# A change to a kernel

A Trainium2 kernel in raw Bass. Each change is traced through the code before it is run; then its result is given, and at the end why.

## The inputs

The reference program's inputs, by name, type and shape:

~~~text
L0_attn_x: float32 [16, 1024, 512]
L0_attn_Wq: float32 [512, 512]
L0_attn_bq: float32 [512]
L0_attn_Wk: float32 [512, 512]
L0_attn_bk: float32 [512]
L0_attn_Wv: float32 [512, 512]
L0_attn_bv: float32 [512]
L0_attn_Wo: float32 [512, 512]
L0_attn_bo: float32 [512]
L0_ffn_gate_w: float32 [8, 512]
L0_ffn_w1: float32 [8, 512, 512]
L0_ffn_b1: float32 [8, 512]
L0_ffn_w2: float32 [8, 512, 512]
L0_ffn_b2: float32 [8, 512]
~~~

## The kernel

This version passes the check below. Parts that the changes do not touch are left out, as marked.

~~~python
from contextlib import ExitStack
import numpy as np
import concourse.bass as bass
import concourse.mybir as mybir
F32 = mybir.dt.float32
F32R = mybir.dt.float32r
I32 = mybir.dt.int32
ALU = mybir.AluOpType
ACT = mybir.ActivationFunctionType
AXX = mybir.AxisListType.X
P = 128
HEADS, HD = 16, 32
D = HEADS * HD
KD = D // P
HPG = P // HD
TPB = 4
BT = TPB * P
E = 8
EH = E // 2
DH = D // 2
HW = DH + EH
LN_EPS = 1e-5
# ... lines 23 to 55 stand in the diff
ALL = ("attn", "proj", "turn")
class Step:
    def __init__(self, i, off, parts, base):
        self.i, self.off, self.parts, self.base = i, off, parts, base
    def has(self, part):
        return part in self.parts
    def lin(self, k, off, c=0):
        return self.i * (2 * k) + (k * off + c)
# ... lines 64 to 70 left out
    def claimed(self, u):
        return self.use(u) + CREDIT
    def freed(self, u):
        return self.use(u) + (1 + CREDIT)
    def filled(self, u):
        return self.use(u) + 1
def banks_of(*kinds):
    return sorted({BANK[u] for u in USES if u[0] in kinds})
class Sem:
    def __init__(self, handle, credit=0):
        self.handle, self.credit = handle, credit
    def at(self, n):
        n = n + self.credit
        assert not isinstance(n, int) or n > 0, "a wait that holds from the start"
        return n
CHOOSE_STEPS, SHIFTED = 20, 2
def attention(nc, ctx, io, n_blocks, keepers, capacity):
# ... lines 88 to 90 left out
    def sb(name, shape, dt=F32):
        return ctx.enter_context(nc.sbuf_tensor(name, shape, dt))[:]
    def ps(name, shape):
        return ctx.enter_context(nc.psum_tensor(name, shape, F32))[:]
    def sem(name, credit=0):
        return Sem(ctx.enter_context(nc.semaphore(name)), credit)
    w_q = [sb(f"wq_{h}", [P, KD, D], F32R) for h in ("hi", "lo")]
    w_k = [sb(f"wk_{h}", [P, KD, D], F32R) for h in ("hi", "lo")]
    w_v = [sb(f"wv_{h}", [P, KD, 2, HW], F32R) for h in ("hi", "lo")]
    w_o = [sb(f"wo_{h}", [P, KD, 2, HW], F32R) for h in ("hi", "lo")]
    x_in = sb("x_in", [P, TPB, D])
# ... lines 102 to 119 stand in the diff
    den = sb("den", [P, BT // 2])
    rden_high = sb("rden_high", [P, BT // 2], F32R)
    rden = sb("rden", [P, BT // 2], F32R)
    lo_rows = sb("lo_rows", [P, 1])
    causal = sb("causal", [P, P])
    diag_blocks = sb("diag_blocks", [P, P])
    head_cols = sb("head_cols", [P, 2, HD])
# ... lines 127 to 146 left out
    gate_o = sb("gate_o", [P, TPB, E])
    order = sb("order", [P, E])
    count = sb("count", [P, 2, E])
    z_a = sb("z_a", [P, TPB, E])
# ... lines 151 to 157 stand in the diff
        ap = ap if len(ap.shape) == 3 else ap.unsqueeze(2)
        return ap.to_broadcast([ap.shape[0], ap.shape[1], n])
    def repeat(ap, n):
        return ap.unsqueeze(1).to_broadcast([ap.shape[0], n, ap.shape[1]])
# ... lines 162 to 168 stand in the diff
    col_load, row_load, ident_set, const_set = (sem("col_load"), sem("row_load"), sem("ident_set"),
                                                sem("const_set"))
    bias_set, high_split, gate_sums, gate_split = (sem("bias_set"), sem("high_split"), sem("gate_sums"),
                                                   sem("gate_split"))
# ... lines 173 to 194 left out
    def split_high(act, name):
        act.wait_ge(w_load[name].handle, 16)
        stage, parts = weights(name)
        act.activation(parts[0], stage, ACT.Copy).then_inc(high_split.handle, 1)
    def split_low(dve, name):
        dve.wait_ge(high_split.handle, SPLITS.index(name) + 1)
        stage, parts = weights(name)
        dve.tensor_tensor(parts[1], stage, parts[0].bitcast(F32), ALU.subtract).then_inc(ready[name].handle, 1)
# ... lines 203 to 227 left out
    def sum_gates(pe):
# ... lines 229 to 236 left out
        for m, g in enumerate((gw, gw_bo)):
            for f in range(KD):
                mm = pe.matmul(kv_ps[:, 0, m * E:(m + 1) * E], ones, g[:, f, :],
# ... lines 240 to 247 left out
    def set_constants(pool):
# ... lines 249 to 270 left out
        for s in range(2):
            v = spread_f[:, s].rearrange("p g (j e) -> p g j e", j=HPG)
            for h in range(2):
                base = -(2 * HPG * s + HPG * h)
                link(pool.affine_select(out=v, in_=v, compare_op=ALU.not_equal, fill=1.0, base=base,
                                        pattern=[[-HD, KD], [-1, HPG], [0, HD]], channel_multiplier=1))
            link(pool.affine_select(out=low[:, s], in_=low[:, s], compare_op=ALU.not_equal, fill=-1.0,
                                    base=base, pattern=[[-HD, KD], [-1, HPG]], channel_multiplier=1))
        for e in range(E):
            link(pool.memset(order[:, e:e + 1], float(E - e)))
        assert n[0] == CONSTS
        pool.wait_ge(row_load.handle, ROWS)
    full = [sem(f"ring_full{k}") for k in range(NBANK)]
# ... lines 284 to 299 stand in the diff
    gx_link, gx_done, z_link, z_done = sem("gx_link"), sem("gx_done", CREDIT), sem("z_link"), sem("z_done", CREDIT)
    waited = {e.engine: sem(f"waited_{n}") for n, e in enumerate((nc.sync, nc.vector, nc.gpsimd))}
    def give(eng, *sems):
        for s in sems:
            eng.sem_inc(s.handle, s.credit)
    loops = (n_blocks - 2) // 2
    base_m1 = per_bank(("turn",))
    base_0 = [a + b for a, b in zip(base_m1, per_bank(("proj", "turn")))]
    def base_at(t):
        return [a + b * t for a, b in zip(base_0, per_bank(ALL))]
    def run(eng, body, after_first=lambda: None):
# ... lines 311 to 316 left out
        t = n_blocks - 2
        body(Step(0, t, ("attn", "proj"), base_at(t)))
        body(Step(0, t + 1, ("attn",), [a + b for a, b in zip(base_at(t), per_bank(("attn", "proj")))]))
    def kv_before(st, c):
# ... lines 321 to 330 stand in the diff
        return st.off % 2 == 1 and c == TPB - 1
    def phi_index(kind, g):
        return 2 * g + (kind == "K")
    chosen, exp_done, counted = sem("chosen"), sem("exp_done"), sem("counted")
# ... lines 335 to 340 left out
    def exponential(act, m):
        a, b = PARTS[m]
        act.wait_ge(chosen.handle, m * CHOOSE_STEPS + SHIFTED)
# ... lines 344 to 346 left out
    def _(sp):
        def load_x(st):
            a = st.off + 2
            if a > 0:
                for k in banks_of("X"):
                    sp.wait_ge(free[k].handle, free[k].at(st.before(k)))
# ... lines 353 to 371 stand in the diff
                sp.sem_inc(waited[sp.engine].handle, 1)
                sp.wait_ge(x1_stat.handle, x1_stat.at(st.lin(TPB, off, c - 1)))
                sp.sem_inc(waited[sp.engine].handle, 1)
            sp.dma_start(res[:, c % 2, :], x_t[st.lin(TPB, off, c), :, :]
                         ).then_inc(res_load[c % 2].handle, 16)
        def store(st, c):
            u = ("O", (c, 1))
            sp.wait_ge(free[BANK[u]].handle, st.freed(u))
            sp.sem_inc(waited[sp.engine].handle, 1)
            sp.dma_start(out_t[st.lin(TPB, st.off, c), :, :], res[:, c % 2, :]
                         ).then_inc(stored[c % 2].handle, 16)
        def body(st):
            t = st.off
            if not st.has("attn"):
# ... lines 386 to 402 stand in the diff
                    load_res(st, *nxt)
                if st.has("proj") or last:
                    store(st, c)
        give(sp, *stored)
        run(sp, body, lambda: load_weights(sp))
        for s in stored:
            sp.wait_ge(s.handle, s.at(n_blocks * TPB // 2 * 16))
            sp.sem_inc(waited[sp.engine].handle, 1)
    @block.tensor
    def _(pe):
        def turn(st, c):
            u = ("X", c)
            pe.wait_ge(free[BANK[u]].handle, st.claimed(u))
            bank = ring[:, BANK[u]]
            pe.wait_ge(x_normed.handle, x_normed.at(st.lin(TPB, st.off + 2, c + 1)))
            for k in range(KD):
                mm = pe.transpose(bank[:, k * P:(k + 1) * P], x_in[:, c, k * P:(k + 1) * P], ident)
            mm.then_inc(full[BANK[u]].handle, 1)
        def project(st, kind, g):
            u = (kind, g)
            w = w_q if kind == "Q" else w_k
            pe.wait_ge(free[BANK[u]].handle, st.claimed(u))
            bank = ring[:, BANK[u]]
            n = 0
            for k in range(KD):
                for a, b in ((0, 0), (0, 1), (1, 0)):
                    mm = pe.matmul(bank, w[a][:, k, g * P:(g + 1) * P], xt[b][:, k, :],
                                   start=n == 0, stop=n == 3 * KD - 1)
                    n += 1
            mm.then_inc(full[BANK[u]].handle, 1)
        def two_halves(st, kind, c, rows, w):
            for h in range(2):
                u = (kind, (c, h))
                pe.wait_ge(free[BANK[u]].handle, st.claimed(u))
                bank = ring[:, BANK[u]]
                n = 0
                for k in range(KD):
                    for a, b in ((0, 0), (0, 1), (1, 0)):
                        mm = pe.matmul(bank[:, 0:HW], rows[a](k), w[b][:, k, h, :],
                                       start=n == 0, stop=n == 3 * KD - 1)
                        n += 1
                mm.then_inc(full[BANK[u]].handle, 1)
        def chunk(st, c, m):
            for kind, j in CHUNKS[c, m]:
                if j == 0 and not st.has("attn"):
                    name = f"w{kind.lower()}_t"
                    pe.wait_ge(ready[name].handle, ready[name].at(READY[name]))
                if kind != "V":
                    project(st, kind, j)
                else:
                    two_halves(st, "V", j, [lambda k, h=h: xt[h][:, k, j * P:(j + 1) * P] for h in range(2)], w_v)
        def denominators(st):
            u = ("DEN", 0)
            pe.wait_ge(free[BANK[u]].handle, st.claimed(u))
            bank = ring[:, BANK[u]]
            pe.wait_ge(prod.handle, prod.at(st.lin(KD, st.off + 1, KD)))
            for g in range(KD):
                for s in range(2):
                    mm = pe.matmul(bank[g * HD:(g + 1) * HD, 0:BT // 2], head_cols[:, s],
# ... lines 462 to 471 stand in the diff
                for s in range(2):
# ... lines 473 to 489 stand in the diff
            bank = ring[:, BANK[u]]
            for g in range(KD):
# ... lines 492 to 499 stand in the diff
            if first_tile(st, c):
                return
            pe.wait_ge(kv_masked.handle, kv_masked.at(kv_before(st, c)))
# ... lines 503 to 517 stand in the diff
            pe.wait_ge(free[BANK[("T", c)]].handle, st.freed(("T", c)))
            for g in range(KD):
                mm = pe.matmul(kv_ps[:, g], k_tok[:, g * P:(g + 1) * P], v_tok[:, c, g * P:(g + 1) * P],
                               start=first_tile(st, c) and g == 0, stop=g == KD - 1, skip_group_check=True)
            mm.then_inc(kv_done.handle, 1)
        def body(st):
            attn, proj, turns = (st.has(p) for p in ALL)
# ... lines 525 to 528 left out
            for c in range(TPB):
                last = c == TPB - 1
# ... lines 531 to 534 left out
                if last and turns:
                    turn(st, 0)
                if c == 1 and not attn:
                    sum_gates(pe)
                if proj:
                    if c == 0:
                        for k in banks_of("X"):
                            pe.wait_ge(free[k].handle, free[k].at(st.before(k)))
# ... lines 543 to 569 stand in the diff
                    turn(st, 3)
                if not proj and not last:
                    start_tile(st, c + 1)
# ... lines 573 to 579 stand in the diff
        for m in range(2):
            mm = pe.matmul(ring[:, 0, 0:E], ones, count[:, m], start=m == 0, stop=m == 1)
        mm.then_inc(counted.handle, 1)
    @block.scalar
    def _(act):
        def relu_exp(st, kind, g):
            u, m = (kind, g), kind == "K"
            act.wait_ge(full[BANK[u]].handle, st.filled(u))
            bank = ring[:, BANK[u]]
            if g:
                act.wait_ge(free[BANK[(kind, g - 1)]].handle, st.freed((kind, g - 1)))
            else:
                for k in banks_of(kind):
                    act.wait_ge(free[k].handle, free[k].at(st.before(k)))
# ... lines 594 to 597 left out
        def turn_hi(st, c):
            act.wait_ge(full[BANK[("X", c)]].handle, st.filled(("X", c)))
            bank = ring[:, BANK[("X", c)]]
            act.activation(xt[0][:, :, c * P:(c + 1) * P], bank.rearrange("p (k t) -> p k t", k=KD),
                                       ACT.Copy).then_inc(xt_hi.handle, 1)
        def chunk(st, c, m):
# ... lines 604 to 627 stand in the diff
                for c in range(TPB):
                    turn_hi(st, c)
                return
            for c in range(TPB):
                last = c == TPB - 1
                if last and proj:
                    u = ("DEN", 0)
                    act.wait_ge(full[BANK[u]].handle, st.filled(u))
                    act.activation(den, ring[:, BANK[u], 0:BT // 2], ACT.Copy,
                                   bias=DEN_EPS).then_inc(free[BANK[u]].handle, 1)
                if attn:
# ... lines 639 to 668 stand in the diff
                    turn_hi(st, 3)
        def split_first():
            split_high(act, "wk_t")
            act.wait_ge(bias_set.handle, BIASES)
        load_biases(act)
        split_high(act, "wq_t")
        run(act, body, split_first)
# ... lines 676 to 685 stand in the diff
                dve.tensor_tensor(kv_diag, kv_ps, repeat(diag_blocks, KD), ALU.mult).then_inc(kv_masked.handle, 1)
        def phi(st, kind, g):
            u, m = (kind, g), kind == "K"
            dve.wait_ge(full[BANK[u]].handle, st.filled(u))
            bank = ring[:, BANK[u]]
            dve.wait_ge(phi_exp.handle, phi_exp.at(st.lin(2 * KD, st.off + 1, phi_index(kind, g) + 1)))
            par = (st.off + 1) % 2
            out = k_t[:, par, g] if m else q_raw[:, g]
            dve.scalar_tensor_tensor(out, bank, bias[:, m, g:g + 1], e_tmp[:, m], ALU.add, ALU.max).then_inc(free[BANK[u]].handle, 1)
        def key_sums(st, g):
# ... lines 696 to 698 left out
            dve.wait_ge(free[BANK[("K", g)]].handle, st.freed(("K", g)))
            start = 0.0 if par == 0 else k_carry[:, g:g + 1]
            dve.tensor_tensor_scan(k_sum[:, g], out, out, start, ALU.add, ALU.max).then_inc(k_scan.handle, 1)
            dve.wait_ge(k_scan.handle, k_scan.at(n))
            dve.tensor_copy(k_carry[:, g:g + 1], k_sum[:, g, BT - 1:BT]).then_inc(k_carried.handle, 1)
        def values(st, c):
            for h in range(2):
                u = ("V", (c, h))
                dve.wait_ge(full[BANK[u]].handle, st.filled(u))
                bank = ring[:, BANK[u]]
                dve.tensor_tensor(v_tok[:, c, h * DH:(h + 1) * DH], bank[:, 0:DH],
                                  bv_row[:, h * DH:(h + 1) * DH], ALU.add)
                dve.tensor_copy(gate_x[:, (st.off + 1) % 2, c, h * EH:(h + 1) * EH], bank[:, DH:HW]).then_inc(free[BANK[u]].handle, 1)
        def chunk(st, c, m):
            for kind, j in CHUNKS[c, m]:
                values(st, j) if kind == "V" else phi(st, kind, j)
        def chunk_sums(st, c, m):
# ... lines 716 to 723 stand in the diff
                dve.tensor_tensor(q_div[:, g], bank, q_raw[:, g], ALU.mult).then_inc(free[BANK[u]].handle, 1)
        def turn_lo(st, c):
            u = ("X", c)
            dve.wait_ge(full[BANK[u]].handle, st.filled(u))
            bank = ring[:, BANK[u]].rearrange("p (k t) -> p k t", k=KD)
            dve.wait_ge(xt_hi.handle, xt_hi.at(st.lin(TPB, st.off + 2, c + 1)))
            t = slice(c * P, (c + 1) * P)
            dve.tensor_tensor(xt[1][:, :, t], bank, xt[0].bitcast(F32)[:, :, t], ALU.subtract).then_inc(free[BANK[u]].handle, 1)
        def moments(st, tiles):
            a = st.off + 2
            for c in tiles:
                dve.wait_ge(x_load[c].handle, x_load[c].at(st.lin(16, a, 16)))
                dve.bn_stats(stats[:, c], x_in[:, c]).then_inc(x_stat.handle, 1)
            if tiles[0] == 0:
                dve.wait_ge(gx_done.handle, gx_done.at(st.lin(1, a - 1)))
            for c in tiles:
                dve.wait_ge(x_stat.handle, x_stat.at(st.lin(TPB, a, c + 1)))
                dve.sem_inc(waited[dve.engine].handle, 1)
                dve.bn_aggr(mv0[:, a % 2, c], stats[:, c]).then_inc(x_aggr.handle, 1)
        def normalise(st, c):
# ... lines 744 to 746 left out
            dve.tensor_scalar(x_in[:, c], x_in[:, c], mv0[:, a % 2, c, 0:1],
                                             rstd0[:, a % 2, c:c + 1], ALU.subtract, ALU.mult).then_inc(x_normed.handle, 1)
        def residual(st, c):
            if c == 0:
                dve.wait_ge(z_done.handle, z_done.at(st.lin(1, st.off)))
            dve.wait_ge(res_bias.handle, res_bias.at(st.lin(TPB, st.off, c + 1)))
            for h in range(2):
                u = ("O", (c, h))
                dve.wait_ge(full[BANK[u]].handle, st.filled(u))
# ... lines 756 to 758 left out
                dve.tensor_tensor(gate_o[:, c, h * EH:(h + 1) * EH], bank[:, DH:HW],
                                             g_bo[:, h * EH:(h + 1) * EH], ALU.add).then_inc(free[BANK[u]].handle, 1)
# ... lines 761 to 765 left out
        def choose(m, steps):
# ... lines 767 to 806 left out
            if 11 in steps:
                dve.tensor_tensor(left, left, z, ALU.add).then_inc(chosen.handle, 1)
# ... lines 809 to 815 left out
            if 14 in steps:
                dve.tensor_tensor(key, eq, order_wide, ALU.mult).then_inc(chosen.handle, 1)
# ... lines 818 to 824 left out
            if 17 in steps:
                dve.tensor_tensor(picked, picked, eq, ALU.add).then_inc(chosen.handle, 1)
                dve.wait_ge(chosen.handle, n + 18)
            if 18 in steps:
                dve.tensor_tensor(z, z, picked, ALU.mult).then_inc(chosen.handle, 1)
                dve.wait_ge(chosen.handle, n + 19)
            if 19 in steps:
                dve.tensor_reduce(count[:, m], picked.rearrange("p t e -> p e t"), AXX, ALU.add).then_inc(chosen.handle, 1)
                dve.wait_ge(chosen.handle, n + 20)
        def body(st):
            attn, proj, turns = (st.has(p) for p in ALL)
            if not attn:
                moments(st, range(TPB))
            if not attn and not proj:
                for c in range(TPB):
                    normalise(st, c)
                for c in range(TPB):
                    turn_lo(st, c)
# ... lines 843 to 854 stand in the diff
                    split_low(dve, "wv_t")
                    split_gates(dve, "wv_t", gw.rearrange("p k (h e) -> p (k h) e", h=2), 0)
                if c == 2 and not attn:
                    split_low(dve, "wo_t")
                    set_gates(dve)
# ... lines 860 to 895 stand in the diff
                if c == 2 and turns:
                    for a in range(TPB):
                        normalise(st, a)
                if last and turns:
# ... lines 900 to 907 stand in the diff
                if attn:
                    residual(st, c)
                if not proj:
                    choose(0, range(SHIFTED + 5 * c + 1 + 2 * (not last), SHIFTED + 5 * c + 3 + 2 * (not last)))
        def set_first():
            set_biases(dve)
            split_low(dve, "wq_t")
# ... lines 915 to 921 stand in the diff
        dve.wait_ge(counted.handle, counted.at(1))
        dve.tensor_scalar(keep, ring[:, 0, 0:E], float(capacity), None, ALU.is_le).then_inc(chosen.handle, 1)
        dve.wait_ge(chosen.handle, chosen.at(2 * CHOOSE_STEPS + 1))
        dve.tensor_reduce(any_kept, keep, AXX, ALU.max)
    @block.gpsimd
    def _(pool):
        def rstds(st):
            a = st.off + 2
            pool.wait_ge(x_aggr.handle, x_aggr.at(st.lin(TPB, a, TPB)))
            pool.sem_inc(waited[pool.engine].handle, 1)
            pool.tensor_scalar(var0[:, a % 2], mv0[:, a % 2, :, 1], LN_EPS, None, ALU.add).then_inc(x_var.handle, 1)
            pool.wait_ge(x_var.handle, x_var.at(st.lin(1, a, 1)))
            pool.tensor_tensor(rstd0[:, a % 2], var0[:, a % 2], neg_half, ALU.pow).then_inc(x_rstd.handle, 1)
        def products(st, g):
            pool.wait_ge(k_carried.handle, k_carried.at(st.lin(KD, st.off + 1, g + 1)))
            pool.tensor_tensor(k_sum[:, g], k_sum[:, g], q_raw[:, g], ALU.mult).then_inc(prod.handle, 1)
        def linked(s, st, off, per):
            n = [0]
            def link(ins):
                n[0] += 1
                ins.then_inc(s.handle, 1)
                pool.wait_ge(s.handle, s.at(st.lin(per, off, n[0])))
            return link
        def gate_in(st):
            b = (st.off + 1) % 2
            link = linked(gx_link, st, st.off + 1, 3)
            pool.wait_ge(free[BANK[("V", (TPB - 1, 1))]].handle, st.freed(("V", (TPB - 1, 1))))
            pool.wait_ge(free[BANK[("V", (TPB - 1, 0))]].handle, st.freed(("V", (TPB - 1, 0))))
# ... lines 950 to 952 left out
            pool.tensor_tensor(gate_x[:, b], gate_x[:, b], z_a, ALU.add).then_inc(gx_done.handle, 1)
        def logits(st):
            b = st.off % 2
            link = linked(z_link, st, st.off, 6)
            pool.wait_ge(free[BANK[("O", (TPB - 1, 1))]].handle, st.freed(("O", (TPB - 1, 1))))
            pool.wait_ge(x1_aggr.handle, x1_aggr.at(st.lin(TPB, st.off, TPB)))
            pool.wait_ge(gx_done.handle, gx_done.at(st.lin(1, st.off, 1)))
            pool.sem_inc(waited[pool.engine].handle, 1)
# ... lines 961 to 963 left out
            link(pool.tensor_tensor(z_b, gate_x[:, b], z_b, ALU.subtract))
            link(pool.tensor_tensor(z_b, z_b, gate_o, ALU.add))
            tiles = st.lin(TPB, st.off)
            link(pool.tensor_tensor(z_all[:, bass.ds(tiles, TPB), :], z_b, over(rstd1, E), ALU.mult))
            pool.tensor_copy(keepers["moments"][:, bass.ds(tiles, TPB), 0:1], mv1[:, :, 0:1]).then_inc(z_done.handle, 1)
            pool.tensor_copy(keepers["moments"][:, bass.ds(tiles, TPB), 1:2], rstd1.unsqueeze(2))
        def chunk(st, c, m):
# ... lines 971 to 994 stand in the diff
                rstds(st)
                return
            for c in range(TPB):
# ... lines 998 to 1004 stand in the diff
                if c == 1 and turns:
# ... lines 1006 to 1012 stand in the diff
                    gate_in(st)
                if last and attn:
# ... lines 1015 to 1022 stand in the diff
def experts(nc, io, n_blocks, keepers):
    wts, keep, any_kept, moments, ident = (keepers[n] for n in ("z_all", "keep", "any_kept", "moments", "ident"))
    out_b = io["out"].rearrange("(n c p) d -> n p c d", c=TPB, p=P)
    with ExitStack() as ctx:
        def sb(name, shape, dt=F32):
            return ctx.enter_context(nc.sbuf_tensor(name, shape, dt))[:]
        def sem(name, credit=0):
            return Sem(ctx.enter_context(nc.semaphore(name)), credit)
# ... lines 1031 to 1041 left out
        pt = ctx.enter_context(nc.psum_tensor("e_pt", [P, TPB, 512], F32))[:]
        ph = ctx.enter_context(nc.psum_tensor("e_ph", [P, 2, 512], F32))[:]
        py = ctx.enter_context(nc.psum_tensor("e_py", [P, 2, 512], F32))[:]
        x1_load, w_load = sem("e_x1_load"), [sem(f"e_w_load{n}") for n in range(2)]
        copied, normed = sem("e_copied"), sem("e_normed")
        turned, turned_out = sem("e_turned"), sem("e_turned_out", CREDIT)
        h_full, h_out = sem("e_h_full"), sem("e_h_out", CREDIT)
        y_full, y_bias, y_added = sem("e_y_full"), sem("e_y_bias"), sem("e_y_added", 2 * TPB)
        out_store, passed = sem("e_out_store", 16), {e.engine: sem(f"e_passed{n}") for n, e in
                                                     enumerate((nc.sync, nc.vector))}
        def give(eng, *sems):
            for s in sems:
                eng.sem_inc(s.handle, s.credit)
# ... lines 1055 to 1091 left out
        def _(dve):
            def body(i):
# ... lines 1094 to 1104 left out
                def add(n, uses, e, idx):
# ... lines 1106 to 1120 left out
        def _(pe):
            def body(i):
                for c in range(TPB):
# ... lines 1124 to 1126 left out
                    for k in range(KD):
                        mm = pe.transpose(pt[:, c, k * P:(k + 1) * P], norm[:, c, k * P:(k + 1) * P], ident)
                    mm.then_inc(turned.handle, 1)
                def expert(n, uses, e, idx):
                    for g in range(KD):
# ... lines 1132 to 1135 left out
                        for k in range(KD):
                            mm = pe.matmul(ph[:, g % 2], w1[:, n, k, g * P:(g + 1) * P], xt[:, k],
# ... lines 1138 to 1140 left out
                    for c in range(TPB):
                        pe.wait_ge(y_added.handle, y_added.at(idx * TPB + c - 1))
                        for g in range(KD):
                            mm = pe.matmul(py[:, c % 2], hid[:, g, c * P:(c + 1) * P], w2[:, n, g],
# ... lines 1145 to 1162 left out
def program(nc, io, n_tok):
    n_tiles = n_tok // P
    with ExitStack() as keep:
        def sb(name, shape, dt=F32):
            return keep.enter_context(nc.sbuf_tensor(name, shape, dt))[:]
# ... lines 1168 to 1194 left out
~~~

## The check

Each version is built for the chip and then run in the instruction-level simulator with its race detector on. The run must end, and the outputs must be finite and agree with the reference within bounds. A version can fail by a data race, a semaphore race, a deadlock, NaN or inf, wrong values, a read of memory that it has not written, or a refusal by the build. The simulator fills memory that was never written with NaN and refuses most reads of bytes that still belong to an earlier tile. The race detector takes semaphore waits and drains, with what follows from them, as order. Queue order serves between TensorE's matmuls and transposes, except in the row-tile case below; on another engine it does not order a compute instruction's write after an earlier compute instruction's read, whatever the distance. It also counts as data races, when nothing orders them, two engines on one PSUM bank and 32-partition quadrant, reads included; two matmuls from different row tiles of one tiling mode into one bank and quadrant; and two Pool instructions in which different Q7 cores both read or both write the same 16 partitions, the cores being counted from each operand's start partition. A wait on an engine's compute instruction covers its earlier compute instructions. Most reads of SBUF or PSUM bytes last written under another tensor's name are refused, padding included.

## Change 1, to the kernel above

~~~diff
--- before.py
+++ after.py
@@ -23,33 +23,42 @@
 DEN_EPS = 1e-6
 CAPACITY_FACTOR = 1.25
 CREDIT = 2
-NBANK = 4
+NBANK = 6
 CHUNKS = {(0, 0): [("Q", 0)], (0, 1): [("K", 0)], (0, 2): [("Q", 1)],
           (1, 0): [("K", 1)], (1, 1): [("Q", 2)], (1, 2): [("K", 2)],
           (2, 0): [("Q", 3)], (2, 1): [("K", 3)], (2, 2): [("V", 0)],
           (3, 0): [("V", 1)], (3, 1): [("V", 2)], (3, 2): [("V", 3)]}
+def scores_of(c):
+    return [("S", (c, j)) for j in range(HPG)]
+def chunk_of(c, n):
+    uses = []
+    for kind, j in CHUNKS[c, n]:
+        uses += [(kind, j)] if kind != "V" else [("V", (j, 0)), ("V", (j, 1))]
+    return uses
 def ring_uses():
     uses = []
     for c in range(TPB):
         last = c == TPB - 1
-        uses += [("DEN", 0)] * last + [("T", c)] + [("X", 0)] * last
-        for n in range(3):
-            if last and n == 1:
-                uses += [("R", 0), ("R", 1)]
-            for kind, j in CHUNKS[c, n]:
-                uses += [(kind, j)] if kind != "V" else [("V", (j, 0)), ("V", (j, 1))]
-            if last and n == 1:
-                uses += [("R", 2), ("R", 3), ("X", 2)]
-            elif last:
-                uses += [("X", n + 1)]
+        uses += [("DEN", 0)] * last + scores_of(c) + [("T", c)] + [("X", 0)] * last
+        uses += chunk_of(c, 0) + [("X", 1)] * last + chunk_of(c, 1) + [("X", 2)] * last
+        uses += [("R", g) for g in range(KD)] * last
+        uses += chunk_of(c, 2) + [("X", 3)] * last + [("O", (c, 0)), ("O", (c, 1))]
+    return uses
+def ring_uses_alone():
+    uses = scores_of(0) + [("T", 0)]
+    for c in range(TPB):
+        if c < TPB - 1:
+            uses += scores_of(c + 1) + [("T", c + 1)]
         uses += [("O", (c, 0)), ("O", (c, 1))]
     return uses
 USES = ring_uses()
-BANK = {u: (n - (n > USES.index(("X", 1)))) % NBANK for n, u in enumerate(USES)}
-assert (len(USES) - 1) % NBANK == 0
+BANK = {u: n % NBANK for n, u in enumerate(USES)}
+assert len(USES) % NBANK == NBANK - 1
 def part_of(kind):
-    return "attn" if kind in ("T", "O") else "turn" if kind == "X" else "proj"
+    return "attn" if kind in ("S", "T", "O") else "turn" if kind == "X" else "proj"
 def uses_of(parts):
+    if parts == ("attn",):
+        return ring_uses_alone()
     return [u for u in USES if part_of(u[0]) in parts]
 def per_bank(parts):
     return [sum(BANK[u] == k for u in uses_of(parts)) for k in range(NBANK)]
@@ -102,18 +111,13 @@
     xt = [sb(f"xt_{h}", [P, KD, BT], F32R) for h in ("hi", "lo")]
     q_raw = sb("q_raw", [P, KD, BT])
     q_div = sb("q_div", [P, KD, BT])
-    k_high = sb("k_high", [P, KD, P], F32R)
-    k_low = sb("k_low", [P, KD, P], F32R)
-    k_more = sb("k_more", [P, KD, 2, P], F32R)
-    q_high = sb("q_high", [P, KD, HPG, P], F32R)
-    q_more = sb("q_more", [P, KD, 2, 2, P], F32R)
     k_t = sb("k_t", [P, 2, KD, BT])
     k_sum = sb("k_sum", [P, KD, BT])
     k_carry = sb("k_carry", [P, KD])
     e_tmp = sb("e_tmp", [P, 2, BT])
     v_tok = sb("v_tok", [P, TPB, D])
     k_tok = sb("k_tok", [P, D])
-    s_mask = sb("s_mask", [P, 2, HPG, P])
+    s_mask = sb("s_mask", [P, HPG, KD, P])
     kv_diag = sb("kv_diag", [P, KD, P])
     o_t = [sb(f"o_{h}", [P, KD, P], F32R) for h in ("hi", "lo")]
     res = sb("res", [P, 2, D])
@@ -151,7 +155,6 @@
     z_b = sb("z_b", [P, TPB, E])
     neg_half = sb("neg_half", [P, TPB])
     ring = ps("ring", [P, NBANK, 512])
-    s_ps = ps("s_ps", [P, 2, HPG, P])
     num_ps = ps("num_ps", [P, KD, P])
     kv_ps = ps("kv_ps", [P, KD, P])
     def over(ap, n):
@@ -162,7 +165,7 @@
     stages = {"wq_t": q_raw, "wk_t": k_t[:, 0], "wv_t": v_tok, "wo_t": k_t[:, 1], "wo": q_div}
     split_of = {"wq_t": w_q, "wk_t": w_k, "wv_t": w_v, "wo_t": w_o}
     SPLITS = list(split_of)
-    spread_f = s_mask
+    spread_f = s_mask[:, 0:2]
     low = kv_diag[:, 0, 0:2 * KD * HPG].rearrange("p (s g j) -> p s g j", s=2, g=KD)
     w_load = {name: sem(f"load_{name}") for name in stages}
     ready = {name: sem(f"ready_{name}") for name in SPLITS}
@@ -284,16 +287,13 @@
     free = [sem(f"ring_free{k}", CREDIT) for k in range(NBANK)]
     x_load = [sem(f"x_load{c}") for c in range(TPB)]
     res_load = [sem(f"res_load{n}") for n in range(2)]
-    hi_parts, lo_parts = sem("hi_parts"), sem("lo_parts")
-    cleared = sem("cleared")
-    more_load = [sem(f"more_load{n}") for n in range(2)]
     stored = [sem(f"stored{n}", 16) for n in range(2)]
     x_stat, x_aggr, x_var, x_rstd, x_normed = (sem("x_stat"), sem("x_aggr"), sem("x_var"),
                                                sem("x_rstd"), sem("x_normed"))
     xt_hi, phi_relu, phi_exp = sem("xt_hi"), sem("phi_relu"), sem("phi_exp")
     k_scan, k_carried, prod = sem("k_scan"), sem("k_carried"), sem("prod")
     den_rec, rden_hi, rden_parts = sem("den_rec"), sem("rden_hi"), sem("rden_parts")
-    scored, masked, summed = sem("scored", CREDIT + 1), sem("masked", CREDIT), sem("summed")
+    summed = sem("summed")
     kv_done, kv_masked = sem("kv_done"), sem("kv_masked")
     o_hi, o_lo, res_bias = sem("o_hi"), sem("o_lo", CREDIT), sem("res_bias")
     x1_stat, x1_aggr = sem("x1_stat", CREDIT), sem("x1_aggr")
@@ -321,10 +321,6 @@
         par = st.off % 2
         per = 2 * TPB - 1
         return st.i * per + (st.off // 2 * per + TPB * par + c)
-    PAIR_ROWS = [slice(2 * HD * p, 2 * HD * (p + 1)) for p in range(2)]
-    HIGHS, LOWS, MORES = 3 + HPG, 1 + HPG, 4 * 16
-    def parts_count(st, per, off, c, h, n):
-        return st.lin(per * 2 * TPB, off, per * (2 * c + h) + n)
     def first_tile(st, c):
         return st.off % 2 == 0 and c == 0
     def last_tile(st, c):
@@ -353,19 +349,6 @@
                     sp.sem_inc(waited[sp.engine].handle, 1)
             for c in range(TPB):
                 sp.dma_start(x_in[:, c, :], x_t[st.lin(TPB, a, c), :, :]).then_inc(x_load[c].handle, 16)
-        def load_more(st, off, c, h):
-            gs = slice(2 * h, 2 * h + 2)
-            sp.wait_ge(hi_parts.handle, hi_parts.at(parts_count(st, HIGHS, off, c, h, HIGHS)))
-            sp.sem_inc(waited[sp.engine].handle, 1)
-            for p in range(2):
-                sp.dma_start(q_more.bitcast(F32)[PAIR_ROWS[1 - p], gs, p],
-                             q_high.bitcast(F32)[PAIR_ROWS[p], gs, 2 * p:2 * p + 2]
-                             ).then_inc(more_load[h].handle, 16)
-            sp.wait_ge(lo_parts.handle, lo_parts.at(parts_count(st, LOWS, off, c, h, 1)))
-            sp.sem_inc(waited[sp.engine].handle, 1)
-            for p in range(2):
-                sp.dma_start(k_more.bitcast(F32)[PAIR_ROWS[1 - p], gs, p],
-                             k_low.bitcast(F32)[PAIR_ROWS[p], gs]).then_inc(more_load[h].handle, 16)
         def load_res(st, off, c):
             if not (off == 0 and c < 2 and isinstance(st.i, int)):
                 sp.wait_ge(stored[c % 2].handle, stored[c % 2].at(st.lin(TPB // 2 * 16, off, c // 2 * 16)))
@@ -386,17 +369,12 @@
                 load_x(st)
                 if st.has("proj"):
                     load_res(st, t + 1, 0)
-                    for h in range(2):
-                        load_more(st, t + 1, 0, h)
                 return
             for c in range(TPB):
                 last = c == TPB - 1
                 nxt = (t + 1, 0) if last else (t, c + 1)
                 if c == 0 and st.has("turn"):
                     load_x(st)
-                if not last or st.has("proj"):
-                    for h in range(2):
-                        load_more(st, *nxt, h)
                 if not st.has("proj") and c:
                     store(st, c - 1)
                 if not last or st.has("proj"):
@@ -462,10 +440,9 @@
                                    k_sum[:, g, s * BT // 2:(s + 1) * BT // 2], start=s == 0, stop=s == 1,
                                    tile_position=(0, g * HD))
             mm.then_inc(full[BANK[u]].handle, 1)
-        def spread_reciprocals(st, groups):
-            if groups[0] == 0:
-                pe.wait_ge(rden_parts.handle, rden_parts.at(st.lin(1, st.off + 1, 1)))
-            for g in groups:
+        def spread_reciprocals(st):
+            pe.wait_ge(rden_parts.handle, rden_parts.at(st.lin(1, st.off + 1, 1)))
+            for g in range(KD):
                 u = ("R", g)
                 pe.wait_ge(free[BANK[u]].handle, st.claimed(u))
                 bank = ring[:, BANK[u]]
@@ -473,17 +450,16 @@
                     mm = pe.matmul(bank[:, s * BT // 2:(s + 1) * BT // 2], spread[:, s, g, :], rden,
                                    start=True, stop=True)
                 mm.then_inc(full[BANK[u]].handle, 1)
-        def scores(st, c, g):
-            idx = st.lin(TPB * KD, st.off, c * KD + g)
-            pe.wait_ge(masked.handle, masked.at(idx - 1))
-            if g % 2 == 0:
-                pe.wait_ge(lo_parts.handle, lo_parts.at(parts_count(st, LOWS, st.off, c, g // 2, LOWS)))
-                pe.wait_ge(more_load[g // 2].handle, more_load[g // 2].at(st.lin(TPB * MORES, st.off, (c + 1) * MORES)))
-            pe.matmul(s_ps[:, g % 2], k_high[:, g], q_high[:, g], start=True, stop=False, skip_group_check=True)
-            for p in range(2):
-                mm = pe.matmul(s_ps[:, g % 2, 2 * p:2 * p + 2], k_more[:, g, p], q_more[:, g, p],
-                               start=False, stop=p == 1, skip_group_check=True)
-            mm.then_inc(scored.handle, 1)
+        def scores(st, c):
+            for u in scores_of(c):
+                pe.wait_ge(free[BANK[u]].handle, st.claimed(u))
+            for g in range(KD):
+                for j, u in enumerate(scores_of(c)):
+                    rows, t = slice(j * HD, (j + 1) * HD), slice(c * P, (c + 1) * P)
+                    mm = pe.matmul(ring[:, BANK[u], g * P:(g + 1) * P], k_t[rows, st.off % 2, g, t], q_div[rows, g, t],
+                                   start=True, stop=True, skip_group_check=True, tile_position=(j * HD, 0))
+                    if g == KD - 1:
+                        mm.then_inc(full[BANK[u]].handle, 1)
         def turn_keys(st, c):
             u = ("T", c)
             pe.wait_ge(free[BANK[u]].handle, st.claimed(u))
@@ -492,8 +468,7 @@
                 mm = pe.transpose(bank[:, g * P:(g + 1) * P], k_t[:, st.off % 2, g, c * P:(c + 1) * P], ident)
             mm.then_inc(full[BANK[u]].handle, 1)
         def start_tile(st, c):
-            scores(st, c, 0)
-            scores(st, c, 1)
+            scores(st, c)
             turn_keys(st, c)
         def from_state(st, c):
             pe.wait_ge(o_lo.handle, o_lo.at(st.lin(TPB, st.off, c)))
@@ -503,15 +478,16 @@
             for g in range(KD):
                 pe.matmul(num_ps[:, g], kv_diag[:, g], q_div[:, g, c * P:(c + 1) * P],
                           start=g == 0, stop=False, skip_group_check=True)
-        def from_tile(st, c, g):
-            pe.wait_ge(masked.handle, masked.at(st.lin(TPB * KD, st.off, c * KD + g + 1)))
-            for j in range(HPG):
-                col = (g * HPG + j) * HD
-                mm = pe.matmul(num_ps[j * HD:(j + 1) * HD, g], v_tok[:, c, col:col + HD],
-                               s_mask[:, g % 2, j], start=first_tile(st, c) and g == 0,
-                               stop=g == KD - 1, skip_group_check=True, tile_position=(0, j * HD))
-            if g == KD - 1:
-                mm.then_inc(summed.handle, 1)
+        def from_tile(st, c):
+            for u in scores_of(c):
+                pe.wait_ge(free[BANK[u]].handle, st.freed(u))
+            for g in range(KD):
+                for j in range(HPG):
+                    col = (g * HPG + j) * HD
+                    mm = pe.matmul(num_ps[j * HD:(j + 1) * HD, g], v_tok[:, c, col:col + HD],
+                                   s_mask[:, j, g], start=first_tile(st, c) and g == 0,
+                                   stop=g == KD - 1, skip_group_check=True, tile_position=(0, j * HD))
+            mm.then_inc(summed.handle, 1)
         def add_state(st, c):
             if last_tile(st, c):
                 return
@@ -543,27 +519,19 @@
                     chunk(st, c, 0)
                 if last and turns:
                     turn(st, 1)
+                if proj:
+                    chunk(st, c, 1)
+                if last and turns:
+                    turn(st, 2)
                 if attn:
                     if c == 0:
                         for k in banks_of("V"):
                             pe.wait_ge(free[k].handle, free[k].at(st.before(k)))
                     from_state(st, c)
-                    from_tile(st, c, 0)
-                    scores(st, c, 2)
-                    from_tile(st, c, 1)
-                    scores(st, c, 3)
+                    from_tile(st, c)
                     add_state(st, c)
-                if proj:
-                    if last:
-                        spread_reciprocals(st, (0, 1))
-                    chunk(st, c, 1)
-                if attn:
-                    from_tile(st, c, 2)
-                    from_tile(st, c, 3)
                 if last and proj:
-                    spread_reciprocals(st, (2, 3))
-                if last and turns:
-                    turn(st, 2)
+                    spread_reciprocals(st)
                 if proj:
                     chunk(st, c, 2)
                 if last and turns:
@@ -573,7 +541,6 @@
                 if attn:
                     pe.wait_ge(o_lo.handle, o_lo.at(st.lin(TPB, st.off, c + 1)))
                     two_halves(st, "O", c, [lambda k, h=h: o_t[h][:, k, :] for h in range(2)], w_o)
-        give(pe, scored)
         pe.wait_ge(ident_set.handle, 1)
         run(pe, body)
         pe.wait_ge(chosen.handle, chosen.at(2 * CHOOSE_STEPS))
@@ -604,24 +571,6 @@
             for kind, j in CHUNKS[c, m]:
                 if kind != "V":
                     relu_exp(st, kind, j)
-        def high_parts(st, off, c, h):
-            gs, t = slice(2 * h, 2 * h + 2), slice(c * P, (c + 1) * P)
-            act.wait_ge(scored.handle, scored.at(st.lin(TPB * KD, off, (c - 1) * KD + 2 * h + 2)))
-            k = k_t[:, off % 2, gs, t]
-            act.activation(k_high[:, gs], k, ACT.Copy).then_inc(hi_parts.handle, 1)
-            for p, rows in enumerate(PAIR_ROWS):
-                act.activation(k_more[rows, gs, p], k[rows], ACT.Copy).then_inc(hi_parts.handle, 1)
-            if off > st.off:
-                act.wait_ge(free[BANK[("R", 2 * h + 1)]].handle, st.freed(("R", 2 * h + 1)))
-            for j in range(HPG):
-                rows = slice(HD * j, HD * (j + 1))
-                act.activation(q_high[rows, gs, j], q_div[rows, gs, t], ACT.Copy).then_inc(hi_parts.handle, 1)
-        def next_high(st, c, h):
-            if c < TPB - 1:
-                if st.has("attn"):
-                    high_parts(st, st.off, c + 1, h)
-            elif st.has("proj"):
-                high_parts(st, st.off + 1, 0, h)
         def body(st):
             attn, proj, turns = (st.has(p) for p in ALL)
             if not attn and not proj:
@@ -639,30 +588,26 @@
                     u = ("T", c)
                     act.wait_ge(full[BANK[u]].handle, st.filled(u))
                     act.activation(k_tok, ring[:, BANK[u]], ACT.Copy).then_inc(free[BANK[u]].handle, 1)
+                if last and proj:
+                    act.wait_ge(den_rec.handle, den_rec.at(st.lin(1, st.off + 1, 1)))
+                    act.activation(rden_high, den, ACT.Copy).then_inc(rden_hi.handle, 1)
                 if last and turns:
                     turn_hi(st, 0)
                 if c in (1, 2) and not attn:
                     split_high(act, ("wv_t", "wo_t")[c - 1])
-                if c == 0 and not attn:
-                    act.wait_ge(cleared.handle, cleared.at(2))
                 if proj:
                     chunk(st, c, 0)
                 if last and turns:
                     turn_hi(st, 1)
-                if last and proj:
-                    act.wait_ge(den_rec.handle, den_rec.at(st.lin(1, st.off + 1, 1)))
-                    act.activation(rden_high, den, ACT.Copy).then_inc(rden_hi.handle, 1)
-                next_high(st, c, 0)
                 if proj:
                     chunk(st, c, 1)
+                if last and turns:
+                    turn_hi(st, 2)
                 if c == 0 and not proj:
                     exponential(act, 0)
                 if attn:
                     act.wait_ge(summed.handle, summed.at(st.lin(TPB, st.off, c + 1)))
                     act.activation(o_t[0], num_ps, ACT.Copy).then_inc(o_hi.handle, 1)
-                if last and turns:
-                    turn_hi(st, 2)
-                next_high(st, c, 1)
                 if proj:
                     chunk(st, c, 2)
                 if last and turns:
@@ -676,10 +621,12 @@
         exponential(act, 1)
     @block.vector
     def _(dve):
-        def mask_scores(st, c, g):
-            idx = st.lin(TPB * KD, st.off, c * KD + g)
-            dve.wait_ge(scored.handle, scored.at(idx + 1))
-            dve.tensor_tensor(s_mask[:, g % 2], s_ps[:, g % 2], repeat(causal, HPG), ALU.mult).then_inc(masked.handle, 1)
+        def mask_scores(st, c, heads=range(HPG)):
+            for j in heads:
+                u = ("S", (c, j))
+                dve.wait_ge(full[BANK[u]].handle, st.filled(u))
+                dve.tensor_tensor(s_mask[:, j], ring[:, BANK[u]].rearrange("p (g t) -> p g t", g=KD),
+                                  repeat(causal, KD), ALU.mult).then_inc(free[BANK[u]].handle, 1)
         def mask_state(st, c):
             if not last_tile(st, c):
                 dve.wait_ge(kv_done.handle, kv_done.at(kv_before(st, c) + 1))
@@ -716,8 +663,8 @@
             for kind, j in CHUNKS[c, m]:
                 if kind == "K":
                     key_sums(st, j)
-        def divide(st, groups):
-            for g in groups:
+        def divide(st):
+            for g in range(KD):
                 u = ("R", g)
                 dve.wait_ge(full[BANK[u]].handle, st.filled(u))
                 bank = ring[:, BANK[u]]
@@ -843,12 +790,17 @@
                 return
             for c in range(TPB):
                 last = c == TPB - 1
-                if attn and (proj or c == 0):
-                    mask_scores(st, c, 0)
-                    mask_scores(st, c, 1)
                 if last and proj:
                     dve.wait_ge(free[BANK[("DEN", 0)]].handle, st.freed(("DEN", 0)))
                     dve.reciprocal(den, den).then_inc(den_rec.handle, 1)
+                if attn and (proj or c == 0):
+                    mask_scores(st, c, (0, 1))
+                if last and proj:
+                    dve.wait_ge(rden_hi.handle, rden_hi.at(st.lin(1, st.off + 1, 1)))
+                    dve.scalar_tensor_tensor(rden, rden_high.bitcast(F32), lo_rows, den,
+                                             ALU.mult, ALU.add).then_inc(rden_parts.handle, 1)
+                if attn and (proj or c == 0):
+                    mask_scores(st, c, (2, 3))
                 if last and turns:
                     turn_lo(st, 0)
                 if c == 1 and not attn:
@@ -860,36 +812,27 @@
                 if proj:
                     chunk(st, c, 0)
                     chunk_sums(st, c, 0)
-                if last and proj:
-                    dve.wait_ge(rden_hi.handle, rden_hi.at(st.lin(1, st.off + 1, 1)))
-                    dve.scalar_tensor_tensor(rden, rden_high.bitcast(F32), lo_rows, den,
-                                                              ALU.mult, ALU.add).then_inc(rden_parts.handle, 1)
                 if last and turns:
                     turn_lo(st, 1)
-                if attn:
-                    mask_scores(st, c, 2)
-                    mask_scores(st, c, 3)
-                    mask_state(st, c)
-                    if c == 0 and not proj:
-                        dve.wait_ge(z_done.handle, z_done.at(st.lin(1, st.off)))
-                        choose(0, range(SHIFTED))
-                    if c == 1 and turns:
-                        moments(st, (0, 1))
-                if last and proj:
-                    divide(st, (0, 1))
+                if c == 1 and attn and turns:
+                    moments(st, (0, 1))
                 if proj:
                     chunk(st, c, 1)
-                if last and proj:
-                    divide(st, (2, 3))
+                if last and turns:
+                    turn_lo(st, 2)
+                if c == 0 and not proj:
+                    dve.wait_ge(z_done.handle, z_done.at(st.lin(1, st.off)))
+                    choose(0, range(SHIFTED))
                 if attn:
                     dve.wait_ge(o_hi.handle, o_hi.at(st.lin(TPB, st.off, c + 1)))
                     dve.tensor_tensor(o_t[1], num_ps, o_t[0].bitcast(F32), ALU.subtract).then_inc(o_lo.handle, 1)
-                if last and turns:
-                    turn_lo(st, 2)
+                    mask_state(st, c)
                 if proj:
                     chunk_sums(st, c, 1)
                 if c == 1 and attn and turns:
                     moments(st, (2, 3))
+                if last and proj:
+                    divide(st)
                 if proj:
                     chunk(st, c, 2)
                     chunk_sums(st, c, 2)
@@ -900,8 +843,7 @@
                     turn_lo(st, 3)
                 if not proj:
                     if not last:
-                        mask_scores(st, c + 1, 0)
-                        mask_scores(st, c + 1, 1)
+                        mask_scores(st, c + 1)
                         choose(0, range(SHIFTED + 5 * c, SHIFTED + 5 * c + 3))
                     else:
                         choose(0, range(SHIFTED + 5 * c, SHIFTED + 5 * c + 1))
@@ -915,7 +857,7 @@
             split_low(dve, "wk_t")
             set_from_constants(dve)
             dve.wait_ge(row_load.handle, ROWS)
-        give(dve, *free, masked, o_lo, x1_stat)
+        give(dve, *free, o_lo, x1_stat)
         run(dve, body, set_first)
         dve.wait_ge(z_done.handle, z_done.at(n_blocks))
         choose(1, range(CHOOSE_STEPS))
@@ -971,24 +913,6 @@
             for kind, j in CHUNKS[c, m]:
                 if kind == "K":
                     products(st, j)
-        def low_parts(st, off, c, h):
-            gs, t = slice(2 * h, 2 * h + 2), slice(c * P, (c + 1) * P)
-            pool.wait_ge(hi_parts.handle, hi_parts.at(parts_count(st, HIGHS, off, c, h, 1)))
-            pool.tensor_tensor(k_low[:, gs], k_t[:, off % 2, gs, t],
-                                              k_high.bitcast(F32)[:, gs], ALU.subtract).then_inc(lo_parts.handle, 1)
-            pool.wait_ge(hi_parts.handle, hi_parts.at(parts_count(st, HIGHS, off, c, h, HIGHS)))
-            for j in range(HPG):
-                pool.wait_ge(lo_parts.handle, lo_parts.at(parts_count(st, LOWS, off, c, h, 1 + j)))
-                rows = slice(HD * j, HD * (j + 1))
-                pool.tensor_tensor(q_more[rows, gs, j // 2, j % 2], q_div[rows, gs, t],
-                                                  q_high.bitcast(F32)[rows, gs, j], ALU.subtract).then_inc(lo_parts.handle, 1)
-            pool.wait_ge(lo_parts.handle, lo_parts.at(parts_count(st, LOWS, off, c, h, LOWS)))
-        def next_low(st, c, h):
-            if c < TPB - 1:
-                if st.has("attn"):
-                    low_parts(st, st.off, c + 1, h)
-            elif st.has("proj"):
-                low_parts(st, st.off + 1, 0, h)
         def body(st):
             attn, proj, turns = (st.has(p) for p in ALL)
             if not attn and not proj:
@@ -998,7 +922,6 @@
                 last = c == TPB - 1
                 if proj:
                     chunk(st, c, 0)
-                next_low(st, c, 0)
                 if attn:
                     pool.wait_ge(res_load[c % 2].handle, res_load[c % 2].at(st.lin(TPB // 2 * 16, st.off, (c // 2 + 1) * 16)))
                     pool.tensor_tensor(res[:, c % 2], res[:, c % 2], bo_row, ALU.add).then_inc(res_bias.handle, 1)
@@ -1006,7 +929,6 @@
                     rstds(st)
                 if proj:
                     chunk(st, c, 1)
-                next_low(st, c, 1)
                 if proj:
                     chunk(st, c, 2)
                 if last and proj:
@@ -1015,8 +937,6 @@
                     logits(st)
         def set_rest():
             set_constants(pool)
-            pool.memset(q_more.bitcast(F32), 0.0).then_inc(cleared.handle, 1)
-            pool.memset(q_high.bitcast(F32), 0.0).then_inc(cleared.handle, 1)
         give(pool, z_done, gx_done)
         set_identity(pool)
         run(pool, body, set_rest)
~~~

### Trace

1. Hunks in order.
 - Ring: `NBANK` 4 to 6, new `scores_of`, `chunk_of`, `ring_uses_alone`, new use order, `BANK = n % NBANK`.
 - Buffers: `k_high`, `k_low`, `k_more`, `q_high`, `q_more`, `s_ps` dropped. `s_mask` becomes `[P, HPG, KD, P]`, and `spread_f = s_mask[:, 0:2]`.
 - Semaphores: `hi_parts`, `lo_parts`, `cleared`, `more_load`, `scored`, `masked` dropped.
 - SP: `load_more` dropped.
 - PE: scores become four 32-row tiles in fp32 into four ring banks. `from_tile` is merged; chunk 1 and X2 precede it, and all R uses follow it.
 - ACT: `high_parts` dropped; `rden_high` and `turn_hi(2)` move earlier.
 - DVE: masks per head; `divide` merged; `mask_state` and `moments` moved.
 - Pool: `low_parts` and two memsets dropped.

2. PSUM. Ring 6 + `num_ps` 1 + `kv_ps` 1 = 8 banks, and before 4 + 2 + 1 + 1 = 8. SBUF shrinks: 24 KiB per partition leaves and 4 KiB arrives. Closed.

3. Bank table, by index in `USES`.
 - c=0: S 0,1,2,3; T 4; Q0 5; K0 0; Q1 1; O 2,3.
 - c=1: S 4,5,0,1; T 2; K1 3; Q2 4; K2 5; O 0,1.
 - c=2: S 2,3,4,5; T 0; Q3 1; K3 2; V0 3,4; O 5,0.
 - c=3: DEN 1; S 2,3,4,5; T 0; X0 1; V1 2,3; X1 4; V2 5,0; X2 1; R 2,3,4,5; V3 0,1; X3 2; O 3,4.
 The counts are 10+10+11+22 = 53, and 53 % 6 = 5 satisfies the assert. The next block starts at bank 0 again, with bank 5 last used by R3.

4. Does PE issue in that order? For c=3 the printed order is turn 0, chunk 0, turn 1, chunk 1, turn 2, from_state/from_tile/add_state, `spread_reciprocals`, chunk 2, turn 3, O. It matches. The calls that open a tile are left out; the verdict takes them as DEN, then start_tile.

5. Could a claim deadlock at c=3? S needs K3, V0 and O(2,0) freed, and T needs O(2,1); DVE does these in tile 2. DVE waits for DEN freed by ACT, takes the reciprocal, masks heads 0 and 1, then waits `rden_hi`. ACT reaches `rden_high` after copying T3, and PE issues T3 without needing any tile 3 mask. X0 needs DEN, V1 needs S(3,0) and S(3,1), X1 needs S(3,2), V2 needs S(3,3) and T3, and X2 needs X0 lowered by `turn_lo(0)`. R0..R3 need V1, X1 and V2 first half. V3 needs V2 second half and X2, and `turn_lo(2)` precedes `divide`. X3, O need R0, R1, R2. No cycle.

6. Tiles 0 to 2 with proj. At c=0, K0 needs S(0,0), Q1 needs S(0,1), O needs S(0,2), S(0,3). At c=1, S needs T0, Q0, K0, Q1, and T1 needs O(0,0). At c=2, S needs T1, K1, Q2, K2, and O needs S(2,3), T2. Every owner is freed by an instruction earlier on DVE or ACT than anything waiting for the claim.

7. The attn-only block. `ring_uses_alone` gives S0,T0,S1,T1,O0,S2,T2,O1,S3,T3,O2,O3, and PE issues `start_tile(st, c + 1)` before O(c). O(0,0) in bank 2 needs T1, which ACT copies at the head of tile 1 after `o_hi` for tile 0. O(2,0) in bank 5 needs S(3,3): DVE runs `mask_scores(st, c + 1)` before `residual(st, c)`. S2 in bank 2 needs O(0,0), freed by `residual(st, 0)`, which waits on nothing later. ACT's `exponential(act, 0)` waits for choose steps that DVE runs before `o_hi`. No cycle.

8. Row tiles: do two of them meet in one bank? Head j reads rows 32j..32j+31 and writes only bank of `("S",(c,j))`; the four banks are distinct. The Trainium skill's PSUM page forbids different row tiles in one bank at the same time; this does not occur. Each `start=True` clears bits only and nothing accumulates there. The increment for j rides on g=3, so DVE reads a bank after its last matmul, while PE writes others. The operands are plain F32, starting at 0/32/64/96. The row position matches the operands' start and column 0 matches the output's, as the tensor-engine page requires.

9. `s_mask`: could `mask_scores(c)` overwrite what `from_tile(c-1)` reads? It waits `full` of S(c,j), issued after `from_tile(c-1)` in both modes, and a wait on a matmul covers PE's earlier ones. PE reads after `freed` of all four uses. The shape of `spread_f` is unchanged because HPG = KD = 4.

10. `q_div` and `k_t`. `divide` waits full of R(g), which follows `from_state(3)` and scores(3) on PE; the write is ordered. The next block's scores claim bank 0, freed by DVE's V3 values after `divide`, so they see all groups and K. `phi` for Q0 writes `q_raw` after bank 5 passes R3 freed, PE, full: the DVE read in `divide` is ordered too. Next-block keys use the other parity of `k_t`.

11. `xt` and `v_tok`. V1, V2, V3 precede X1, X2, X3 on PE, so turned columns are rewritten only after use. `v_tok[:, 3]` is rewritten after full of V3, which follows `from_tile(3)` and `add_state(3)`.

12. State. `mask_state` now follows `o_lo`; it waits `kv_done`, which PE raises after T is freed by ACT and no DVE step. `from_state(c+1)` waits `kv_masked`. In `num_ps`, at the first tile each column tile starts its own quadrant at g=0; elsewhere `from_state` starts the bank. ACT reads after `summed` and DVE after `o_hi`, so the readers do not meet.

13. Denominator. DVE writes `den`, ACT reads after `den_rec`, DVE reads after `rden_hi`, PE reads after `rden_parts`. The old PE read of `rden` is covered by the full waits in the previous `divide`.

14. Lost waits. `cleared` guarded only the deleted buffers in the printed lines. PE still gets Pool's `head_cols` through `prod` and DVE's `spread` through `rden_parts`. SP's `load_res` has its own `stored` and `x1_stat` waits, and `load_x` waits banks 1, 2, 4, which hold every X. Gate reads wait V(3,1) and V(3,0) explicitly. The final count in ring bank 0 comes after `chosen`, which is after `residual(2)` freed O(2,1).

15. Prologue. For turn alone, X uses banks 1,4,1,2 and X2 waits `turn_lo(0)`. With proj, DEN in bank 1 follows Q3 and X0 follows DEN. `wo` staged in `q_div` is consumed at c=1, before `divide`.

16. Weighing. No fault was met. The riskiest new access is the row-tiled scores into ring banks, closed by one bank per head and by `for u in scores_of(c): pe.wait_ge(free[BANK[u]].handle, st.claimed(u))`. What remains is left-out lines and the builder's view of the row tile shape. The forecast is a pass.

Verdict before the run: it passes the check (chance of passing: 82 in 100).

### Result

The version passed the check. It also gave the right result on a Trainium2 chip.

## Why change 1 passed

A near version deadlocked:

~~~text
DeadlockException: Deadlock detected!
simulate(): machine quiescent with 20 timeline(s) still parked — deadlock:
  core 0 I-2656: parked on SemWait { wait: SyncWait { sync_type: semaphore, id: 155, ant_name: Some("o_lo"), wait_mode: sem_ge_imm, wait_value: Some(127), wait_reg: None }, receive_overhead_ns: 12 }
  core 0 I-3311: parked on SemWait { wait: SyncWait { sync_type: semaphore, id: 166, ant_name: Some("chosen"), wait_mode: sem_ge_imm, wait_value: Some(2), wait_reg: None }, receive_overhead_ns: 8 }
[cut]
~~~

From that version to this one:

~~~diff
--- before.py
+++ after.py
@@ -821,11 +821,11 @@
                 if last and turns:
                     turn_lo(st, 2)
+                if c == 0 and not proj:
+                    dve.wait_ge(z_done.handle, z_done.at(st.lin(1, st.off)))
+                    choose(0, range(SHIFTED))
                 if attn:
                     dve.wait_ge(o_hi.handle, o_hi.at(st.lin(TPB, st.off, c + 1)))
                     dve.tensor_tensor(o_t[1], num_ps, o_t[0].bitcast(F32), ALU.subtract).then_inc(o_lo.handle, 1)
                     mask_state(st, c)
-                    if c == 0 and not proj:
-                        dve.wait_ge(z_done.handle, z_done.at(st.lin(1, st.off)))
-                        choose(0, range(SHIFTED))
                 if proj:
                     chunk_sums(st, c, 1)
~~~

The weak place is the last block, with attention alone, at `c == 0`. ACT runs `exponential(act, 0)` before it writes `o_t[0]`. That call begins with `act.wait_ge(chosen.handle, m * CHOOSE_STEPS + SHIFTED)`, which is 2 for `m = 0`. DVE must therefore run `choose(0, range(SHIFTED))` before it waits for `o_hi`. The passing version does so: the `if c == 0 and not proj:` block stands above `dve.wait_ge(o_hi.handle, ...)`.

The near version puts that block below `mask_state(st, c)`. DVE then waits for `o_hi`, which ACT raises only after `chosen` reaches 2, and DVE alone raises `chosen`. The message shows `chosen` parked at 2, which fits ACT. It also shows `o_lo` parked at 127. That is 125 plus the credit of 2, and 125 = 4 * 31 + 1: tile 0 of block 31. PE, likely the waiter, has that value in the wait before `two_halves(st, "O", ...)`. DVE's own wait on `o_hi` is likely among the cut lines.

The rule comes from the code: each engine's waits run in program order, so this circle cannot open. The message confirms it.

The trace in hindsight. The forecast was right. Step 7 decided it: "waits for choose steps that DVE runs before `o_hi`" is exactly the order that the near version breaks.

Step 12 is false in "no DVE step". PE reaches `add_state(st, c)` only after `from_tile(st, c)`, which waits for the four `("S", (c, j))` uses that DVE's `mask_scores` frees. Those masks precede `mask_state` on DVE, so no circle follows.

Steps 4, 14 and 15 rested partly on left-out lines: the calls that open a tile, the constants' route to PE, and the use of `wo` in `q_div`. The simulator pass settles them for the check. The correct chip result agrees for the run made there.

To carry over. When a change moves DVE steps around a wait in a block that runs only part of the work, follow the partner engine's program order in that block: whatever it waits for before its increment must be issued above the wait for that increment.
